# A change to a kernel

A Trainium2 kernel in Tile. Each change is traced through the code before it is run; then its result is given, and at the end why.

## The kernel

This version passes the check below. Parts that the changes do not touch are left out, as marked.

~~~python
from collections import deque
from contextlib import ExitStack
import concourse.bass as bass
import concourse.tile as tile
from concourse import mybir
from concourse.bass import ts
from concourse.masks import make_identity
from concourse._compat import with_exitstack
FP = mybir.dt.float32
BF = mybir.dt.bfloat16
I32 = mybir.dt.int32
AF = mybir.ActivationFunctionType
ALU = mybir.AluOpType
AX = mybir.AxisListType
PSUM = bass.MemoryType.PSUM
P = 128
QB = 512
SUPPRESS = 20.0
EPS = 1e-5
def spans(total, step):
    return [(a, min(step, total - a)) for a in range(0, total, step)]
# ... lines 22 to 27 stand in the diff
    NQ = S // P
    NC = C // P
    NCT = CT // P
    NB = S // QB
    QT = QB // P
    TCH = spans(T, P)
    NT = len(TCH)
    TBK = spans(T, 512)
    NK = len(TBK)
    TAIL, NTAIL = TBK[-1]
    masked_names = ["L0_xattn_", "L2_xattn_", "L3_xattn_"]
    NP = 17
    const = ctx.enter_context(tc.tile_pool(name="const", bufs=1))
    weights = ctx.enter_context(tc.tile_pool(name="weights", bufs=2))
    heads = ctx.enter_context(tc.tile_pool(name="heads", bufs=2))
    probs = ctx.enter_context(tc.tile_pool(name="probs", bufs=NP))
    work = ctx.enter_context(tc.tile_pool(name="work", bufs=2))
    small = ctx.enter_context(tc.tile_pool(name="small", bufs=2))
    dram = ctx.enter_context(tc.tile_pool(name="dram", bufs=1, space=bass.MemoryType.DRAM))
    ps_s = ctx.enter_context(tc.tile_pool(name="ps_s", bufs=2, space=PSUM))
    ps_b = ctx.enter_context(tc.tile_pool(name="ps_b", bufs=1, space=PSUM))
    ps_o = ctx.enter_context(tc.tile_pool(name="ps_o", bufs=1, space=PSUM))
    ps_m = ctx.enter_context(tc.tile_pool(name="ps_m", bufs=1, space=PSUM))
# ... lines 51 to 57 stand in the diff
            out=x_sb[:, a : a + n, :],
            in_=x[0, a * P : (a + n) * P, :].rearrange("(n p) c -> p n c", p=P),
        )
    xT_dram = [dram.tile([NB, P, NC, QB], FP, name=f"xT{l}") for l in range(4)]
    ctxT_dram = dram.tile([NK, P, NCT, 512], FP, name="ctxT")
    NL = len(masked_names)
    NTOK = 4 * NL
    def token_numbers():
        idx = const.tile([P, NTOK], I32, name="tok_idx")
        for l, name in enumerate(masked_names):
            for s, which in ((0, "A"), (2, "B")):
                nc.sync.dma_start(
                    out=idx[:, 4 * l + s : 4 * l + s + 2],
                    in_=t[name + "token_indices_" + which]
# ... lines 72 to 81 stand in the diff
        pos = probs.tile([P, N], FP, name="p")
        nc.gpsimd.iota(
            pos[:, :NT], pattern=[[P, NT]], base=0, channel_multiplier=1,
            allow_small_or_imprecise_dtypes=True,
        )
        nc.gpsimd.iota(
            pos[:, NT:], pattern=[[1, NTAIL]], base=TAIL, channel_multiplier=0,
# ... lines 89 to 91 left out
        def across(v):
            return v.rearrange("p (j o) -> p j o", o=1).to_broadcast(square)
        def along(v):
            return v.rearrange("p (o i) -> p o i", o=1).to_broadcast(square)
        before = probs.tile(square, FP, name="p")
        nc.gpsimd.memset(before, 1.0)
        nc.gpsimd.affine_select(
            before, before, pattern=[[1, NTOK], [-1, NTOK]], compare_op=ALU.is_gt, fill=0.0,
            base=0, channel_multiplier=0,
        )
# ... lines 102 to 126 stand in the diff
        def at_positions(v):
            return v.rearrange("p (n o) -> p n o", o=1).to_broadcast(wide)
        test = probs.tile(wide, FP, name="p")
# ... lines 130 to 146 stand in the diff
        n = TBK[i][1]
        nc.sync.dma_start(out=ct[:, :, :n], in_=ctxT_dram[i, :, :, :n])
        return ct
    def first_context_slice(i):
        ct = work.tile([P, NCT, 512], FP, name="ct")
        for c in range(4 * i, min(4 * i + 4, NT)):
            a, n = TCH[c]
            rows = probs.tile([P, CT], FP, name="p")
            nc.gpsimd.indirect_dma_start(
                out=rows[:n, :], out_offset=None, in_=cond[0],
                in_offset=bass.IndirectOffsetOnAxis(ap=src_rows[:n, c : c + 1], axis=0),
# ... lines 158 to 169 stand in the diff
    MX, RA, RB, RE = 0, 3, 6, 9
    HALVES = (0, 64)
    max_keys = const.tile([P, P], BF, name="max_keys")
    tail_keys = [const.tile([P, NTAIL], BF, name=f"tail_keys{l}") for l in range(NL)]
    max_cols = const.tile([P, QT, P], FP, name="max_cols")
    bias_rows = const.tile([P, S], BF, name="bias_rows")
    def three_parts(src, shape, put):
# ... lines 177 to 195 stand in the diff
            three_parts(masks[:, m, :], [NQ], lambda i: parts[:, 3 * m + i, :])
# ... lines 197 to 234 stand in the diff
    for name in masked_names:
        bo_of.append(const.tile([P, C], FP, name="bo_" + name))
        nc.gpsimd.dma_start(
            out=bo_of[-1],
            in_=t[name + "bo"].rearrange("(o c) -> o c", o=1).to_broadcast((P, C)),
# ... lines 240 to 249 left out
    class Block:
        pass
    class Masked:
        BLOCKS, HEADS = 8, 2
        SUBS = [(0, 1)]
        def __init__(self, l):
            self.l, self.name = l, masked_names[l]
        def load(self, n):
            u = Block()
            u.layer, u.n = self, n
# ... lines 260 to 290 stand in the diff
                    u.pv = ps_m.tile([P, 4, P], FP, name="pm")
# ... lines 292 to 328 stand in the diff
            pass
    class Grouped:
        BLOCKS, HEADS = 4, 2
        SUBS = [(0, 1), (2, 3)]
        name = "L1_xattn_"
        OWN = 32
        Q_PARTS = (0, 0, 0, 1, 1, 1, 2, 2)
        K_PARTS = (0, 1, 2, 0, 1, 2, 0, 1)
        def stackers(self, kind, parts):
            both = [const.tile([P, 4, 8, 16], BF, name=f"{kind}{x}") for x in "ab"]
# ... lines 339 to 347 left out
        def load(self, n):
            u = Block()
            u.layer, u.n = self, n
            if n == 0:
                self.sel_q = self.stackers("sel_q", self.Q_PARTS)
                self.sel_k = self.stackers("sel_k", self.K_PARTS)
                self.last_q = const.tile([P, 2, P], BF, name="last_q")
                self.last_k = const.tile([P, 4, P], BF, name="last_k")
                nc.gpsimd.memset(self.last_q, 0.0)
                nc.gpsimd.memset(self.last_k, 0.0)
                for h, r in enumerate(HALVES):
                    to = slice(r + self.OWN, r + self.OWN + 16)
                    for i in range(2):
                        j = 64 + 16 * self.SUBS[i][h]
                        nc.gpsimd.tensor_copy(self.last_q[:, i, to], ident[:, j : j + 16])
                    for g in range(4):
                        j = 64 + 16 * g
                        nc.gpsimd.tensor_copy(self.last_k[:, g, to], ident[:, j : j + 16])
                self.wk = weights.tile([P, NCT, 2, 64], FP, name="wk")
                self.wv = weights.tile([P, NCT, 64], FP, name="wv")
                for half in range(2):
                    nc.sync.dma_start(
                        out=self.wk[:, :, half, :],
                        in_=t[self.name + "wk"].rearrange("(k p) f -> p k f", p=P),
                    )
                nc.sync.dma_start(
                    out=self.wv, in_=t[self.name + "wv"].rearrange("(k p) f -> p k f", p=P)
                )
            u.wq = weights.tile([P, NC, 2, 64], FP, name="wq")
            for half in range(2):
                nc.sync.dma_start(
# ... lines 379 to 435 stand in the diff
                if k1 == NCT:
                    self.split(u.pk[:, :n], self.ka[:, a : a + n], self.kb[:, a : a + n], 1.0)
            def stacked(a, n):
                self.stack(
                    u.k8[:, a : a + n], self.sel_k, u.n, self.ka[:, a : a + n],
                    self.kb[:, a : a + n],
# ... lines 442 to 452 stand in the diff
                first, last = 4 * i, min(4 * i + 4, NT) - 1
                if c == first:
                    u.pv = ps_m.tile([P, 4, 64], FP, name="pm")
# ... lines 456 to 468 stand in the diff
                        nc.gpsimd.tensor_copy(
# ... lines 470 to 487 stand in the diff
            if unit.sub == 0:
                xt = unit.load_x()
# ... lines 490 to 496 stand in the diff
                    if k == NC - 1:
                        u.qab = heads.tile([P, 2, QB], BF, name="q")
                        self.split(unit.pq, u.qab[:, 0, :], u.qab[:, 1, :], 16 ** -0.5)
                found.append([lambda k=k: queries(k) for k in range(NC)])
            def stacked(h):
                if h == 0:
                    unit.q8 = work.tile([P, 2, QB], BF, name="q8", bufs=3)
                self.stack(
                    unit.q8[:, h, :], self.sel_q, unit.pair[h], u.qab[:, 0, :], u.qab[:, 1, :]
# ... lines 506 to 538 stand in the diff
    def new_rows_groups(l, b):
        layer, found = layers[l], []
        for q in range(b * QT, (b + 1) * QT):
            def thunk(q=q):
                if q == b * QT:
                    layer.before(b)
                    layer.xt = work.tile([P, NC, QB], FP, name="xT")
                layer.transpose_x(layer.xt, q)
                if q == b * QT + QT - 1:
                    nc.sync.dma_start(out=xT_dram[l][b], in_=layer.xt)
            found.append([thunk])
        return found
    class Unit:
        def __init__(self, l, u, b, sub):
            self.l, self.u, self.b, self.sub = l, u, b, sub
            self.layer = u.layer
            self.pair = self.layer.SUBS[sub]
            self.masked = isinstance(self.layer, Masked)
            self.p = [None] * NT
        @staticmethod
        def rows(h):
            return slice(64 * h, 64 * h + 64)
        def load_x(self):
            xt = work.tile([P, NC, QB], FP, name="xT")
            nc.sync.dma_start(out=xt, in_=xT_dram[self.l][self.b])
            return xt
# ... lines 565 to 567 left out
            else:
                self.grouped_scores(c, spare)
        def masked_scores(self, c):
            a, m = TCH[c]
# ... lines 572 to 595 stand in the diff
            s = spare()
            full = QT * (NK - 1)
            if i < full:
                q, k = divmod(i, NK - 1)
                todo = [(q, *TBK[k], 0)]
            else:
# ... lines 602 to 615 stand in the diff
                )
        def maxima(self, h):
            if h == 0:
                self.ntop = small.tile([P, 2, QT], FP, name="ntop")
# ... lines 620 to 662 stand in the diff
                elif c:
                    nc.gpsimd.tensor_tensor(self.sums[:m], self.sums[:m], p[:m], ALU.add)
# ... lines 665 to 680 stand in the diff
            if c == 0:
# ... lines 682 to 694 stand in the diff
        def denominators(self, q0):
            if q0 == 0:
                self.pd = ps_m.tile([P, QT, 2], FP, name="pm")
# ... lines 698 to 727 stand in the diff
        def finish_groups(self):
            halves = range(0, QT, 2)
            return [[lambda q0=q0: self.denominators(q0) for q0 in halves]] + [
                [lambda q0=q0: self.project(q0)] for q0 in halves
            ]
    blocks = [(l, n) for l, layer in enumerate(layers) for n in range(layer.BLOCKS)]
    tok = token_numbers()
    made = {(0, 0): layers[0].load(0)}
    src_rows, src_tail = key_order(tok)
    def run(groups):
        for group in groups:
            for piece in group:
# ... lines 740 to 754 stand in the diff
        for b in range(NB):
            for sub in range(len(layers[l].SUBS)):
                units.append((i, b, sub))
    of = {}
    def unit_of(k):
        if k not in of:
            i, b, sub = units[k]
            of[k] = Unit(blocks[i][0], made[blocks[i]], b, sub)
        return of[k]
    class Pieces:
        def __init__(self):
            self.now, self.urgent, self.fill = deque(), deque(), deque()
        def pop(self):
            if not self.now:
                queue = self.urgent or self.fill
                if not queue:
                    return
                self.now.extend(queue.popleft())
            self.now.popleft()()
        def close(self):
            while self.now:
                self.now.popleft()()
        def flush(self, queue):
            self.close()
            while queue:
                run([queue.popleft()])
# ... lines 781 to 786 stand in the diff
        l, n = blocks[i + 1]
# ... lines 788 to 804 stand in the diff
        if n + 1 < layers[l].BLOCKS or not of[k].last:
            return
        if l + 1 < len(layers):
            pieces.urgent.extend(new_rows_groups(l + 1, b))
            return
        def store():
            for q in range(b * QT, (b + 1) * QT):
                nc.sync.dma_start(out=out[0, ts(q, P), :], in_=x_sb[:, q, :])
        pieces.urgent.append([store])
    DELAY, LAG = 2, 1
    N = len(units) * NT
    turn = 0
    run(unit_of(0).layer.unit_groups(unit_of(0)))
    for step in range(N + NT + DELAY + LAG):
        ka, ca = divmod(step, NT)
        kb, cb = divmod(step - NT - DELAY, NT)
        kv, cv = divmod(step - NT - DELAY - LAG, NT)
        scoring = unit_of(ka) if ka < len(units) else None
        exping = of[kb] if 0 <= kb < len(units) else None
        valuing = of[kv] if 0 <= kv < len(units) else None
        if scoring and ca == 0:
# ... lines 826 to 831 stand in the diff
                ahead = units[ka + 1]
                pieces.flush(pieces.urgent)
        three = not (scoring and scoring.masked) and not (exping and exping.masked)
        def spare():
            nonlocal turn
            turn += 1
            if three and turn % 3 == 0:
                return ps_b.tile([P, 2, QB], FP, name="b")
            return ps_s.tile([P, 2, QB], FP, name="s")
# ... lines 841 to 846 left out
        top = of[ka - 1] if ka and ca < 2 and ka - 1 < len(units) else None
# ... lines 848 to 850 left out
        if top and ca == 1:
            pieces.close()
            top.maxima_rows()
        if valuing:
            valuing.values(cv)
        if top and ca == 0:
            top.maxima(1)
        if top and ca == 1:
            top.maxima_spread()
# ... lines 860 to 865 stand in the diff
        if not top:
            pieces.pop()
            if pieces.left() > 4 * NT:
                pieces.pop()
    pieces.flush(pieces.urgent)
_PARTS = {
    "L0_xattn_": ["Wq", "Wk", "Wv", "Wo", "bo", "token_indices_A", "token_indices_B"],
    "L1_xattn_": ["wq", "wk", "wv", "wo", "norm_w"],
    "L2_xattn_": ["Wq", "Wk", "Wv", "Wo", "bo", "token_indices_A", "token_indices_B"],
# ... lines 875 to 897 left out
~~~

## The check

Each version is built for the chip and then run in the instruction-level simulator with its race detector on. The run must end, and the outputs must be finite and agree with the reference within bounds. A version can fail by a data race, a semaphore race, a deadlock, NaN or inf, wrong values, a read of memory that it has not written, or a refusal by the build. The simulator fills memory that was never written with NaN and refuses most reads of bytes that still belong to an earlier tile. Tile gives a tile its slot at its first write; tiles of one tag take their slots in the order in which the code first writes them, while other ready work may be reordered; a deadlock over slots is found when the kernel is built. The race detector takes semaphore waits and drains, with what follows from them, as order. Queue order serves between TensorE's matmuls and transposes, except in the row-tile case below; on another engine it does not order a compute instruction's write after an earlier compute instruction's read, whatever the distance. It also counts as data races, when nothing orders them, two engines on one PSUM bank and 32-partition quadrant, reads included; two matmuls from different row tiles of one tiling mode into one bank and quadrant; and two Pool instructions in which different Q7 cores both read or both write the same 16 partitions, the cores being counted from each operand's start partition. A wait on an engine's compute instruction covers its earlier compute instructions. Most reads of SBUF or PSUM bytes last written under another tensor's name are refused, padding included.

## Change 1, to the kernel above

~~~diff
--- before.py
+++ after.py
@@ -22,6 +22,12 @@
 @with_exitstack
 def tile_cross_attention_stack(ctx: ExitStack, tc: tile.TileContext, t: dict, out: bass.AP):
     nc = tc.nc
+    class InOrder:
+        def __init__(self, engine):
+            self.engine = engine
+        def __getattr__(self, name):
+            return lambda *a, **k: tc.keep_in_program_order(getattr(self.engine, name)(*a, **k))
+    tensor, vector, scalar = InOrder(nc.tensor), InOrder(nc.vector), InOrder(nc.scalar)
     x, cond = t["x"], t["ctx_2048"]
     _, S, C = x.shape
     _, T, CT = cond.shape
@@ -51,7 +57,7 @@
     ident = const.tile([P, P], FP, name="ident")
     make_identity(nc, ident)
     ones = const.tile([P, 1], FP, name="ones")
-    nc.vector.memset(ones, 1.0)
+    vector.memset(ones, 1.0)
     x_sb = const.tile([P, NQ, C], FP, name="x_sb")
     for a, n in spans(NQ, 4):
         nc.scalar.dma_start(
@@ -72,10 +78,10 @@
                     .rearrange("(o s) -> o s", o=1).to_broadcast((P, 2)),
                 )
         tok = const.tile([P, NTOK], FP, name="tok")
-        nc.vector.tensor_copy(tok, idx)
+        vector.tensor_copy(tok, idx)
         wrap = small.tile([P, NTOK], FP, name="wrap", bufs=1)
-        nc.vector.tensor_scalar(wrap, tok, 0.0, float(T), ALU.is_lt, ALU.mult)
-        nc.vector.tensor_tensor(tok, tok, wrap, ALU.add)
+        vector.tensor_scalar(wrap, tok, 0.0, float(T), ALU.is_lt, ALU.mult)
+        vector.tensor_tensor(tok, tok, wrap, ALU.add)
         return tok
     def key_order(tok):
         N = NT + NTAIL
@@ -102,25 +108,25 @@
         pair = probs.tile(square, FP, name="p")
         first = const.tile([P, NTOK], FP, name="first")
         keep = small.tile([P, NTOK], FP, name="keep", bufs=1)
-        nc.vector.tensor_tensor(pair, across(tok), along(tok), ALU.is_equal)
-        nc.vector.tensor_tensor(pair, pair, before, ALU.mult)
-        nc.vector.tensor_reduce(first, pair, AX.X, ALU.max)
-        nc.vector.tensor_scalar(first, first, 0.0, None, ALU.is_equal)
-        nc.vector.scalar_tensor_tensor(first, tok, 0.0, first, ALU.is_ge, ALU.mult)
-        nc.vector.scalar_tensor_tensor(first, tok, float(T), first, ALU.is_lt, ALU.mult)
+        vector.tensor_tensor(pair, across(tok), along(tok), ALU.is_equal)
+        vector.tensor_tensor(pair, pair, before, ALU.mult)
+        vector.tensor_reduce(first, pair, AX.X, ALU.max)
+        vector.tensor_scalar(first, first, 0.0, None, ALU.is_equal)
+        vector.scalar_tensor_tensor(first, tok, 0.0, first, ALU.is_ge, ALU.mult)
+        vector.scalar_tensor_tensor(first, tok, float(T), first, ALU.is_lt, ALU.mult)
         rank = const.tile([P, NTOK], FP, name="rank")
-        nc.vector.tensor_tensor(pair, along(tok), across(tok), ALU.is_lt)
-        nc.vector.tensor_tensor(pair, pair, along(first), ALU.mult)
-        nc.vector.tensor_reduce(rank, pair, AX.X, ALU.add)
+        vector.tensor_tensor(pair, along(tok), across(tok), ALU.is_lt)
+        vector.tensor_tensor(pair, pair, along(first), ALU.mult)
+        vector.tensor_reduce(rank, pair, AX.X, ALU.add)
         count = small.tile([P, 1], FP, name="count", bufs=1)
-        nc.vector.tensor_reduce(count, first, AX.X, ALU.add)
+        vector.tensor_reduce(count, first, AX.X, ALU.add)
         where = small.tile([P, NTOK], FP, name="where", bufs=1)
-        nc.vector.tensor_tensor(where, tok, rank, ALU.subtract)
-        nc.vector.tensor_tensor(where, where, first, ALU.mult)
-        nc.vector.tensor_scalar(keep, first, -4.0 * T, 4.0 * T, ALU.mult, ALU.add)
-        nc.vector.tensor_tensor(where, where, keep, ALU.add)
+        vector.tensor_tensor(where, tok, rank, ALU.subtract)
+        vector.tensor_tensor(where, where, first, ALU.mult)
+        vector.tensor_scalar(keep, first, -4.0 * T, 4.0 * T, ALU.mult, ALU.add)
+        vector.tensor_tensor(where, where, keep, ALU.add)
         mine = small.tile([P, NTOK], FP, name="mine", bufs=1)
-        nc.vector.tensor_tensor(mine, tok, first, ALU.mult)
+        vector.tensor_tensor(mine, tok, first, ALU.mult)
         wide = [P, N, NTOK]
         def tokens_of(v):
             return v.rearrange("p (o j) -> p o j", o=1).to_broadcast(wide)
@@ -130,17 +136,17 @@
         src = const.tile([P, N], FP, name="src")
         spec = probs.tile([P, N], FP, name="p")
         place = probs.tile([P, N], FP, name="p")
-        nc.vector.tensor_tensor(test, at_positions(pos), tokens_of(where), ALU.is_ge)
-        nc.vector.tensor_reduce(src, test, AX.X, ALU.add)
-        nc.vector.tensor_tensor(src, src, pos, ALU.add)
-        nc.vector.tensor_scalar(place, pos, count, float(T), ALU.add, ALU.subtract)
-        nc.vector.scalar_tensor_tensor(src, place, 0.0, src, ALU.is_lt, ALU.mult)
-        nc.vector.tensor_tensor(test, at_positions(place), tokens_of(rank), ALU.is_equal)
-        nc.vector.tensor_tensor(test, test, tokens_of(mine), ALU.mult)
-        nc.vector.tensor_reduce(spec, test, AX.X, ALU.add)
-        nc.vector.tensor_tensor(src, src, spec, ALU.add)
+        vector.tensor_tensor(test, at_positions(pos), tokens_of(where), ALU.is_ge)
+        vector.tensor_reduce(src, test, AX.X, ALU.add)
+        vector.tensor_tensor(src, src, pos, ALU.add)
+        vector.tensor_scalar(place, pos, count, float(T), ALU.add, ALU.subtract)
+        vector.scalar_tensor_tensor(src, place, 0.0, src, ALU.is_lt, ALU.mult)
+        vector.tensor_tensor(test, at_positions(place), tokens_of(rank), ALU.is_equal)
+        vector.tensor_tensor(test, test, tokens_of(mine), ALU.mult)
+        vector.tensor_reduce(spec, test, AX.X, ALU.add)
+        vector.tensor_tensor(src, src, spec, ALU.add)
         rows = const.tile([P, NT], I32, name="src_rows")
-        nc.vector.tensor_copy(rows, src[:, :NT])
+        vector.tensor_copy(rows, src[:, :NT])
         return rows, src[:, NT:]
     def context_slice(i):
         ct = work.tile([P, NCT, 512], FP, name="ct")
@@ -158,12 +164,12 @@
             )
             pt = ps_s.tile([P, NCT, P], FP, name="s")
             for k in range(NCT):
-                nc.tensor.transpose(pt[:, k, :n], rows[:n, ts(k, P)], ident[:n, :n])
+                tensor.transpose(pt[:, k, :n], rows[:n, ts(k, P)], ident[:n, :n])
             to = ct[:, :, a - 512 * i : a - 512 * i + n]
             if c % 2:
-                nc.vector.tensor_copy(to, pt[:, :, :n])
+                vector.tensor_copy(to, pt[:, :, :n])
             else:
-                nc.scalar.copy(to, pt[:, :, :n])
+                scalar.copy(to, pt[:, :, :n])
         n = TBK[i][1]
         nc.sync.dma_start(out=ctxT_dram[i, :, :, :n], in_=ct[:, :, :n])
         return ct
@@ -177,19 +183,19 @@
         rest = src
         for i in range(2):
             part = small.tile([P, *shape], BF, name=f"part{i}")
-            nc.vector.tensor_copy(part, rest)
-            nc.vector.tensor_copy(put(i), part)
+            vector.tensor_copy(part, rest)
+            vector.tensor_copy(put(i), part)
             less = small.tile([P, *shape], FP, name=f"less{i}")
-            nc.vector.tensor_tensor(less, rest, part, ALU.subtract)
+            vector.tensor_tensor(less, rest, part, ALU.subtract)
             rest = less
-        nc.vector.tensor_copy(put(2), rest)
+        vector.tensor_copy(put(2), rest)
     def token_rows():
         masks = probs.tile([P, 2, NQ], FP, name="p")
         with nc.allow_non_contiguous_dma(reason="2048 values of a mask, once"):
             nc.sync.dma_start(out=masks[:, 0, :], in_=t["mask_S_fk1"].rearrange("(n p) -> p n", p=P))
             nc.sync.dma_start(out=masks[:, 1, :], in_=t["mask_S_fk0"].rearrange("(n p) -> p n", p=P))
-        nc.vector.tensor_scalar(masks, masks, -1.0, 1.0, ALU.mult, ALU.add)
-        nc.vector.tensor_scalar(masks, masks, -SUPPRESS, None, ALU.mult)
+        vector.tensor_scalar(masks, masks, -1.0, 1.0, ALU.mult, ALU.add)
+        vector.tensor_scalar(masks, masks, -SUPPRESS, None, ALU.mult)
         nc.gpsimd.memset(max_cols, 0.0)
         parts = probs.tile([P, 6, NQ], FP, name="p")
         for m in range(2):
@@ -197,38 +203,38 @@
         row_of = small.tile([P, 3], FP, name="row_of", bufs=1)
         for j, (r0, r1) in enumerate(((MX, RA), (RA, RB), (RB, RE))):
             for h in HALVES:
-                nc.vector.tensor_reduce(
+                vector.tensor_reduce(
                     row_of[h : h + 64, j : j + 1], ident[h : h + 64, h + r0 : h + r1], AX.X, ALU.add
                 )
         for b in range(NB):
             for h in HALVES:
-                nc.vector.tensor_copy(
+                vector.tensor_copy(
                     max_cols[:, :, h + RA : h + RE],
                     parts[:, :, b * QT : (b + 1) * QT].rearrange("p r q -> p q r"),
                 )
             pt = ps_m.tile([P, QT, P], FP, name="pm")
             for q in range(QT):
-                nc.tensor.transpose(pt[:, q, :], max_cols[:, q, :], ident)
-            nc.vector.tensor_copy(bias_rows[:, ts(b, QB)], pt.rearrange("p a b -> p (a b)"))
+                tensor.transpose(pt[:, q, :], max_cols[:, q, :], ident)
+            vector.tensor_copy(bias_rows[:, ts(b, QB)], pt.rearrange("p a b -> p (a b)"))
         nc.gpsimd.memset(max_cols, 0.0)
-        nc.vector.memset(max_keys, 0.0)
+        vector.memset(max_keys, 0.0)
         for h in HALVES:
-            nc.vector.memset(max_keys[h : h + RA, :], 1.0)
+            vector.memset(max_keys[h : h + RA, :], 1.0)
         for l in range(NL):
             marks = probs.tile([P, 2, NTAIL], FP, name="p")
             for to, j in ((0, 0), (1, 2)):
-                nc.vector.tensor_scalar(
+                vector.tensor_scalar(
                     marks[:, to, :], src_tail, tok[:, 4 * l + j : 4 * l + j + 1], None,
                     ALU.is_equal,
                 )
-                nc.vector.scalar_tensor_tensor(
+                vector.scalar_tensor_tensor(
                     marks[:, to, :], src_tail, tok[:, 4 * l + j + 1 : 4 * l + j + 2],
                     marks[:, to, :], ALU.is_equal, ALU.max,
                 )
             only = probs.tile([P, NTAIL], FP, name="p")
-            nc.vector.tensor_tensor(only, marks[:, 0, :], marks[:, 1, :], ALU.is_gt)
-            nc.vector.tensor_scalar(tail_keys[l], only, row_of[:, 1:2], row_of[:, 0:1], ALU.mult, ALU.add)
-            nc.vector.scalar_tensor_tensor(
+            vector.tensor_tensor(only, marks[:, 0, :], marks[:, 1, :], ALU.is_gt)
+            vector.tensor_scalar(tail_keys[l], only, row_of[:, 1:2], row_of[:, 0:1], ALU.mult, ALU.add)
+            vector.scalar_tensor_tensor(
                 tail_keys[l], marks[:, 1, :], row_of[:, 2:3], tail_keys[l], ALU.mult, ALU.add
             )
     bo_of = []
@@ -260,31 +266,33 @@
             u.wq = weights.tile([P, NC, P], FP, name="wq")
             u.wk = weights.tile([P, NCT, P], FP, name="wk")
             u.wv = weights.tile([P, NCT, P], FP, name="wv")
-            u.wo = weights.tile([P, C], FP, name="wo")
             for to, w in ((u.wq, "Wq"), (u.wk, "Wk"), (u.wv, "Wv")):
                 nc.sync.dma_start(
                     out=to,
                     in_=t[self.name + w][:, ts(n, P)].rearrange("(k p) f -> p k f", p=P),
                 )
-            nc.sync.dma_start(out=u.wo, in_=t[self.name + "Wo"][ts(n, P), :])
             return u
+        def load_wo(self, u):
+            u.wo = weights.tile([P, C], FP, name="wo")
+            nc.sync.dma_start(out=u.wo, in_=t[self.name + "Wo"][ts(u.n, P), :])
         def wo(self, u, sub):
             return u.wo
         def key_groups(self, u, slices):
             def begin():
                 u.kT = heads.tile([P, T], FP, name="kT")
+            def begin_values():
                 u.v = heads.tile([P, NT, P], FP, name="v")
             def keys(i, k0, k1):
                 a, n = TBK[i]
                 if k0 == 0:
                     u.pk = ps_m.tile([P, 512], FP, name="pm")
                 for k in range(k0, k1):
-                    nc.tensor.matmul(
+                    tensor.matmul(
                         u.pk[:, :n], u.wk[:, k, :], slices[i][:, k, :n],
                         start=(k == 0), stop=(k == NCT - 1),
                     )
                 if k1 == NCT:
-                    nc.scalar.copy(u.kT[:, a : a + n], u.pk[:, :n])
+                    scalar.copy(u.kT[:, a : a + n], u.pk[:, :n])
             def values(i, c):
                 first, last = 4 * i, min(4 * i + 4, NT) - 1
                 if c == first:
@@ -292,37 +300,37 @@
                 a, m = TCH[c]
                 a -= 512 * i
                 for k in range(NCT):
-                    nc.tensor.matmul(
+                    tensor.matmul(
                         u.pv[:m, c - first, :], slices[i][:, k, a : a + m], u.wv[:, k, :],
                         start=(k == 0), stop=(k == NCT - 1),
                     )
                 if c == last:
                     n = last + 1 - first
-                    nc.scalar.copy(u.v[:m, first : first + n, :], u.pv[:m, :n, :])
-            found = [[begin]]
+                    scalar.copy(u.v[:m, first : first + n, :], u.pv[:m, :n, :])
+            first, second = [[begin]], [[begin_values]]
             for i in range(NK):
-                found.append([lambda i=i: keys(i, 0, 2), lambda i=i: keys(i, 2, NCT)])
-                found.append(
+                first.append([lambda i=i: keys(i, 0, 2), lambda i=i: keys(i, 2, NCT)])
+                second.append(
                     [lambda i=i, c=c: values(i, c) for c in range(4 * i, min(4 * i + 4, NT))]
                 )
-            return found
+            return first, second
         def unit_groups(self, unit):
             xt = unit.load_x()
             def queries(k):
                 if k == 0:
                     unit.pq = ps_m.tile([P, QB], FP, name="pm")
-                nc.tensor.matmul(
+                tensor.matmul(
                     unit.pq, unit.u.wq[:, k, :], xt[:, k, :], start=(k == 0), stop=(k == NC - 1)
                 )
                 if k == NC - 1:
                     unit.q = heads.tile([P, QB], FP, name="q")
-                    nc.scalar.mul(unit.q, unit.pq, 64 ** -0.5)
+                    scalar.mul(unit.q, unit.pq, 64 ** -0.5)
             return [[lambda k=k: queries(k) for k in range(NC)]]
         def transpose_x(self, xt, q):
             pt = ps_m.tile([P, NC, P], FP, name="pm")
             for k in range(NC):
-                nc.tensor.transpose(pt[:, k, :], x_sb[:, q, ts(k, P)], ident)
-            nc.scalar.copy(xt[:, :, ts(q % QT, P)], pt)
+                tensor.transpose(pt[:, k, :], x_sb[:, q, ts(k, P)], ident)
+            scalar.copy(xt[:, :, ts(q % QT, P)], pt)
             bo = bo_of[self.l]
             nc.gpsimd.tensor_tensor(x_sb[:, q, :], x_sb[:, q, :], bo, ALU.add)
         def before(self, b):
@@ -379,57 +387,60 @@
                     out=u.wq[:, :, half, :],
                     in_=t[self.name + "wq"][:, ts(n, 64)].rearrange("(k p) f -> p k f", p=P),
                 )
+            return u
+        def load_wo(self, u):
             u.wo_of = weights.tile([P, 2, C], FP, name="wo")
             nc.gpsimd.memset(u.wo_of, 0.0)
             for i in range(2):
                 for h, r in enumerate(HALVES):
-                    j = 64 * n + 16 * self.SUBS[i][h]
+                    j = 64 * u.n + 16 * self.SUBS[i][h]
                     nc.sync.dma_start(
                         out=u.wo_of[r : r + 16, i, :], in_=t[self.name + "wo"][j : j + 16, :]
                     )
-            return u
         def wo(self, u, sub):
             return u.wo_of[:, sub, :]
         def split(self, src, a, b, scale):
             top = slice(64, P)
-            nc.scalar.mul(a, src, scale)
+            scalar.mul(a, src, scale)
             rest = work.tile([P, 512], FP, name="rest", bufs=1)
             less = rest[top, : src.shape[1]]
-            nc.vector.scalar_tensor_tensor(
+            vector.scalar_tensor_tensor(
                 less, src[top], scale, a[top], ALU.mult, ALU.subtract
             )
-            nc.vector.tensor_copy(a[top], less)
-            nc.vector.tensor_tensor(b[top], less, a[top], ALU.subtract)
+            vector.tensor_copy(a[top], less)
+            vector.tensor_tensor(b[top], less, a[top], ALU.subtract)
         def stack(self, dst, sel, j, a, b):
             n = a.shape[1]
             ps = ps_m.tile([P, 512], FP, name="pm")
-            nc.tensor.matmul(
+            tensor.matmul(
                 ps[:, :n], sel[0][:, j].rearrange("p t d -> p (t d)"), a, start=True, stop=False
             )
-            nc.tensor.matmul(
+            tensor.matmul(
                 ps[:, :n], sel[1][64:, j].rearrange("p t d -> p (t d)"), b[64:],
                 start=False, stop=True,
             )
-            nc.vector.tensor_copy(dst, ps[:, :n])
+            vector.tensor_copy(dst, ps[:, :n])
         def key_groups(self, u, slices):
             def begin():
                 kT = heads.tile([P, T], FP, name="kT")
                 both = kT[:, :].bitcast(BF)
                 u.k8, u.k9 = both[:, :T], both[:, T:]
+                if u.n == 0:
+                    self.ka = heads.tile([P, T], BF, name="ka", bufs=1)
+                    self.kb = heads.tile([P, T], BF, name="kb", bufs=1)
+            def begin_values():
                 u.v = heads.tile([P, NT, P], FP, name="v")
                 nc.gpsimd.memset(u.v, 0.0)
                 for r in HALVES:
                     nc.gpsimd.memset(u.v[:, :, r + 16 : r + 17], 1.0)
                 if u.n == 0:
-                    self.ka = heads.tile([P, T], BF, name="ka", bufs=1)
-                    self.kb = heads.tile([P, T], BF, name="kb", bufs=1)
                     self.vs = heads.tile([P, NT, 64], FP, name="vs", bufs=1)
             def keys(i, k0, k1):
                 a, n = TBK[i]
                 if k0 == 0:
                     u.pk = ps_m.tile([P, 512], FP, name="pm")
                 for k in range(k0, k1):
-                    nc.tensor.matmul(
+                    tensor.matmul(
                         u.pk[:, :n], self.wk[:, k].rearrange("p h d -> p (h d)"),
                         slices[i][:, k, :n], start=(k == 0), stop=(k == NCT - 1),
                     )
@@ -442,11 +453,11 @@
                 )
             def last(a, n):
                 ps = ps_m.tile([P, 512], FP, name="pm")
-                nc.tensor.matmul(
+                tensor.matmul(
                     ps[:, :n], self.last_k[64:, u.n, :], self.kb[64:, a : a + n],
                     start=True, stop=True,
                 )
-                nc.scalar.activation(
+                scalar.activation(
                     u.k9[:, a : a + n], ps[:, :n], AF.Identity, bias=one_row
                 )
             def values(i, c):
@@ -456,13 +467,13 @@
                 a, m = TCH[c]
                 a -= 512 * i
                 for k in range(NCT):
-                    nc.tensor.matmul(
+                    tensor.matmul(
                         u.pv[:m, c - first, :], slices[i][:, k, a : a + m], self.wv[:, k, :],
                         start=(k == 0), stop=(k == NCT - 1),
                     )
                 if c == last:
                     n = last + 1 - first
-                    nc.scalar.copy(self.vs[:m, first : first + n, :], u.pv[:m, :n, :])
+                    scalar.copy(self.vs[:m, first : first + n, :], u.pv[:m, :n, :])
             def spread():
                 for r in HALVES:
                     for c0, n, m in ((0, NT - 1, P), (NT - 1, 1, TCH[-1][1])):
@@ -470,18 +481,17 @@
                             u.v[:m, c0 : c0 + n, r : r + 16],
                             self.vs[:m, c0 : c0 + n, ts(u.n, 16)],
                         )
-            found = [[begin]]
+            first, second = [[begin]], [[begin_values]]
             if u.n == 0:
                 for i in range(NK):
-                    found.append([lambda i=i: keys(i, 0, 2), lambda i=i: keys(i, 2, NCT)])
-                    found.append(
+                    first.append([lambda i=i: keys(i, 0, 2), lambda i=i: keys(i, 2, NCT)])
+                    second.append(
                         [lambda i=i, c=c: values(i, c) for c in range(4 * i, min(4 * i + 4, NT))]
                     )
-            found.append([spread])
             for a, n in TBK:
-                found.append([lambda a=a, n=n: stacked(a, n)])
-                found.append([lambda a=a, n=n: last(a, n)])
-            return found
+                first.append([lambda a=a, n=n: stacked(a, n)])
+                first.append([lambda a=a, n=n: last(a, n)])
+            return first, second + [[spread]]
         def unit_groups(self, unit):
             u = unit.u
             found = []
@@ -490,7 +500,7 @@
                 def queries(k):
                     if k == 0:
                         unit.pq = ps_m.tile([P, QB], FP, name="pm")
-                    nc.tensor.matmul(
+                    tensor.matmul(
                         unit.pq, u.wq[:, k].rearrange("p h d -> p (h d)"), xt[:, k, :],
                         start=(k == 0), stop=(k == NC - 1),
                     )
@@ -506,33 +516,33 @@
                 )
             def last():
                 ps = ps_m.tile([P, QB], FP, name="pm")
-                nc.tensor.matmul(
+                tensor.matmul(
                     ps, self.last_q[64:, unit.sub, :], u.qab[64:, 1, :], start=True, stop=True
                 )
                 unit.max_rows = work.tile([P, QB], BF, name="max_rows", bufs=3)
-                nc.scalar.copy(unit.max_rows, ps)
+                scalar.copy(unit.max_rows, ps)
             return found + [[lambda: stacked(0)], [lambda: stacked(1)], [last]]
         def before(self, b):
             squares = small.tile([P, QT], FP, name="squares")
             for q in range(QT):
                 sq = work.tile([P, C], FP, name="xrow")
-                nc.scalar.activation(
+                scalar.activation(
                     sq, x_sb[:, b * QT + q, :], AF.Square, accum_out=squares[:, q : q + 1]
                 )
             rms = small.tile([P, QT], FP, name="rms")
-            nc.vector.tensor_scalar(rms, squares, 1.0 / C, EPS, ALU.mult, ALU.add)
-            nc.scalar.activation(rms, rms, AF.Sqrt)
+            vector.tensor_scalar(rms, squares, 1.0 / C, EPS, ALU.mult, ALU.add)
+            scalar.activation(rms, rms, AF.Sqrt)
             self.inv = small.tile([P, QT], FP, name="inv")
-            nc.vector.reciprocal(self.inv, rms)
+            vector.reciprocal(self.inv, rms)
         def transpose_x(self, xt, q):
             xn = work.tile([P, C], FP, name="xrow")
             r = q % QT
-            nc.vector.tensor_scalar(xn, x_sb[:, q, :], self.inv[:, r : r + 1], None, ALU.mult)
+            vector.tensor_scalar(xn, x_sb[:, q, :], self.inv[:, r : r + 1], None, ALU.mult)
             pt = ps_m.tile([P, NC, P], FP, name="pm")
             for k in range(NC):
-                nc.tensor.transpose(pt[:, k, :], xn[:, ts(k, P)], ident)
+                tensor.transpose(pt[:, k, :], xn[:, ts(k, P)], ident)
             for k in range(NC):
-                nc.vector.tensor_scalar(
+                vector.tensor_scalar(
                     xt[:, k, ts(q % QT, P)], pt[:, k, :], normw[:, k : k + 1], None, ALU.mult
                 )
     layers = [Masked(0), Grouped(), Masked(1), Masked(2)]
@@ -572,24 +582,24 @@
             s = ps_s.tile([P, 2, QB], FP, name="s")
             for h in range(2):
                 r = self.rows(h)
-                nc.tensor.matmul(
+                tensor.matmul(
                     s[:m, h, :], self.u.kT[r, a : a + m], self.q[r, :],
                     start=True, stop=(a != TAIL),
                 )
             if a == TAIL:
                 for h in range(2):
                     r = self.rows(h)
-                    nc.tensor.matmul(
+                    tensor.matmul(
                         s[:m, h, :], tail_keys[self.layer.l][r, :], bias_rows[r, ts(self.b, QB)],
                         start=False, stop=True,
                     )
             p = self.p[c] = probs.tile([P, 2, QB], FP, name="p")
-            nc.scalar.copy(p[:m], s[:m])
+            scalar.copy(p[:m], s[:m])
             if c == 1:
                 self.top = work.tile([P, 2, QB], FP, name="top", bufs=1)
-                nc.vector.tensor_tensor(self.top, s, self.p[0], ALU.max)
+                vector.tensor_tensor(self.top, s, self.p[0], ALU.max)
             elif c:
-                nc.vector.tensor_tensor(self.top[:m], s[:m], self.top[:m], ALU.max)
+                vector.tensor_tensor(self.top[:m], s[:m], self.top[:m], ALU.max)
         def grouped_scores(self, i, spare):
             if i == 0:
                 self.top = small.tile([P, 2, QT, NK], FP, name="row_top")
@@ -602,14 +612,14 @@
                 todo = [(q, TAIL, NTAIL, q * NTAIL) for q in range(QT)]
             for q, a, n, at in todo:
                 for h in range(2):
-                    nc.tensor.matmul(
+                    tensor.matmul(
                         s[:, h, at : at + n], self.q8[:, h, ts(q, P)], self.u.k8[:, a : a + n],
                         start=True, stop=True,
                     )
             if i < full:
-                nc.vector.tensor_reduce(self.top[:, :, q, k : k + 1], s, AX.X, ALU.max)
+                vector.tensor_reduce(self.top[:, :, q, k : k + 1], s, AX.X, ALU.max)
             else:
-                nc.vector.tensor_reduce(
+                vector.tensor_reduce(
                     self.top[:, :, :, NK - 1],
                     s[:, :, : QT * NTAIL].rearrange("p h (q k) -> p h q k", k=NTAIL),
                     AX.X, ALU.max,
@@ -620,43 +630,43 @@
             if self.masked:
                 pt = ps_m.tile([P, QT, P], FP, name="pm")
                 for q in range(QT):
-                    nc.tensor.transpose(pt[:, q, :], self.top[:, h, ts(q, P)], ident)
-                nc.vector.tensor_reduce(self.ntop[:, h, :], pt, AX.X, ALU.max, negate=True)
+                    tensor.transpose(pt[:, q, :], self.top[:, h, ts(q, P)], ident)
+                vector.tensor_reduce(self.ntop[:, h, :], pt, AX.X, ALU.max, negate=True)
             elif h == 0:
-                nc.vector.tensor_reduce(self.ntop, self.top, AX.X, ALU.max, negate=True)
+                vector.tensor_reduce(self.ntop, self.top, AX.X, ALU.max, negate=True)
             if h == 1:
                 by_half = max_cols.rearrange("p q (h c) -> p h q c", h=2)
                 three_parts(self.ntop, [2, QT], lambda i: by_half[:, :, :, MX + i])
         def maxima_rows(self):
             pt = ps_m.tile([P, QT, P], FP, name="pm")
             for q in range(QT):
-                nc.tensor.transpose(pt[:, q, :], max_cols[:, q, :], ident)
+                tensor.transpose(pt[:, q, :], max_cols[:, q, :], ident)
             rows = pt.rearrange("p a b -> p (a b)")
             if self.masked:
                 self.max_rows = work.tile([P, QB], BF, name="max_rows", bufs=3)
-                nc.scalar.copy(self.max_rows, rows)
+                scalar.copy(self.max_rows, rows)
             else:
                 for r in HALVES:
-                    nc.vector.tensor_copy(self.max_rows[r : r + RA, :], rows[r : r + RA, :])
+                    vector.tensor_copy(self.max_rows[r : r + RA, :], rows[r : r + RA, :])
         def maxima_spread(self):
             if not self.masked:
                 return
             self.less = ps_b.tile([P, 2, QB], FP, name="b")
             for h in range(2):
                 r = self.rows(h)
-                nc.tensor.matmul(
+                tensor.matmul(
                     self.less[:, h, :], max_keys[r, :], self.max_rows[r, :], start=True, stop=True
                 )
         def subtract(self, c):
             if self.masked:
                 m = TCH[c][1]
-                nc.vector.tensor_tensor(self.p[c][:m], self.p[c][:m], self.less[:m], ALU.add)
+                vector.tensor_tensor(self.p[c][:m], self.p[c][:m], self.less[:m], ALU.add)
         def exp(self, c, spare):
             u = self.u
             a, m = TCH[c]
             if self.masked:
                 p = self.p[c]
-                nc.scalar.activation(p[:m], p[:m], AF.Exp)
+                scalar.activation(p[:m], p[:m], AF.Exp)
                 if c == 1:
                     self.sums = work.tile([P, 2, QB], FP, name="sums")
                     nc.gpsimd.tensor_tensor(self.sums, self.p[0], p, ALU.add)
@@ -665,16 +675,16 @@
                 return
             s = spare()
             for h in range(2):
-                nc.tensor.matmul(
+                tensor.matmul(
                     s[:m, h, :], u.k8[:, a : a + m], self.q8[:, h, :], start=True, stop=False
                 )
             for h in range(2):
                 r = self.rows(h)
-                nc.tensor.matmul(
+                tensor.matmul(
                     s[:m, h, :], u.k9[r, a : a + m], self.max_rows[r, :], start=False, stop=True
                 )
             p = self.p[c] = probs.tile([P, 2, QB], FP, name="p")
-            nc.scalar.activation(p[:m], s[:m], AF.Exp)
+            scalar.activation(p[:m], s[:m], AF.Exp)
         def values(self, c):
             u = self.u
             _, m = TCH[c]
@@ -682,13 +692,13 @@
                 self.po = ps_o.tile([P, QB], FP, name="po")
             for h in range(2):
                 r = self.rows(h)
-                nc.tensor.matmul(
+                tensor.matmul(
                     self.po[r, :], u.v[:m, c, r], self.p[c][:m, h, :],
                     start=(c == 0), stop=(c == NT - 1),
                 )
             if c == NT - 1:
                 self.oT = work.tile([P, QB], FP, name="oT", bufs=1)
-                nc.scalar.copy(self.oT, self.po)
+                scalar.copy(self.oT, self.po)
         @property
         def last(self):
             return self.sub == len(self.layer.SUBS) - 1
@@ -698,30 +708,30 @@
             for q in range(q0, q0 + 2):
                 if self.masked:
                     for h in range(2):
-                        nc.tensor.matmul(
+                        tensor.matmul(
                             self.pd[:, q, h : h + 1], self.sums[:, h, ts(q, P)], ones,
                             start=True, stop=True,
                         )
                 else:
-                    nc.tensor.matmul(
+                    tensor.matmul(
                         self.pd[:, q, :], self.oT[:, ts(q, P)], den_rows, start=True, stop=True
                     )
             if q0 + 2 == QT:
                 self.rden = small.tile([P, QT, 2], FP, name="rden")
-                nc.vector.reciprocal(self.rden, self.pd)
+                vector.reciprocal(self.rden, self.pd)
         def project(self, q0):
             wo = self.layer.wo(self.u, self.sub)
             py = ps_s.tile([P, 2, 2, C], FP, name="s")
             for h in range(2):
                 r = self.rows(h)
                 for q in range(2):
-                    nc.tensor.matmul(
+                    tensor.matmul(
                         py[:, h, q, :], self.oT[r, ts(q0 + q, P)], wo[r, :], start=True, stop=True
                     )
             for q in range(2):
                 to = x_sb[:, self.b * QT + q0 + q, :]
                 for h in range(2):
-                    nc.vector.scalar_tensor_tensor(
+                    vector.scalar_tensor_tensor(
                         to, py[:, h, q, :], self.rden[:, q0 + q, h : h + 1], to,
                         ALU.mult, ALU.add,
                     )
@@ -740,15 +750,13 @@
                 piece()
     for b in range(NB):
         run(new_rows_groups(0, b))
-    first_keys = None
     slices = []
-    found = deque()
+    found = layers[0].key_groups(made[0, 0], slices)
     for i in range(NK):
         slices.append(first_context_slice(i))
-        if not found:
-            found.extend(layers[0].key_groups(made[0, 0], slices))
-            run([found.popleft()])
-        run([found.popleft(), found.popleft()])
+        for groups in found:
+            run(groups[(i + 1 if i else 0) : i + 2])
+    layers[0].load_wo(made[0, 0])
     token_rows()
     units = []
     for i, (l, n) in enumerate(blocks):
@@ -781,6 +789,7 @@
         def left(self):
             return len(self.now) + sum(map(len, self.urgent)) + sum(map(len, self.fill))
     pieces = Pieces()
+    later = deque()
     def start_block(i):
         if i + 1 == len(blocks):
             return
@@ -788,17 +797,18 @@
         layer = layers[l]
         nxt = made[l, n] = layer.load(n)
         slices = {}
-        def load(i):
-            slices[i] = context_slice(i)
-        groups = layer.key_groups(nxt, slices)
-        if isinstance(layer, Masked) or n == 0:
-            for j in range(NK):
-                groups[1 + 2 * j] = [lambda j=j: load(j)] + groups[1 + 2 * j]
-            load0 = groups[1].pop(0)
-            load1 = groups[3].pop(0)
-            load0()
-            load1()
-        pieces.fill.extend(groups)
+        def with_slices(groups):
+            if isinstance(layer, Masked) or n == 0:
+                def load(j):
+                    slices[j] = context_slice(j)
+                for j in range(NK):
+                    groups[max(j, 0)].append(lambda j=j: load(j))
+            return groups
+        first, second = layer.key_groups(nxt, slices)
+        grouped = i and not isinstance(layers[blocks[i - 1][0]], Masked)
+        (later if grouped else pieces.fill).extend(with_slices(first))
+        later.append([lambda: layer.load_wo(nxt)])
+        later.extend(with_slices(second))
     def after(k):
         i, b, _ = units[k]
         l, n = blocks[i]
@@ -826,6 +836,8 @@
             i, b, sub = units[ka]
             if b == 0 and sub == 0:
                 pieces.flush(pieces.urgent)
+                pieces.fill.extend(later)
+                later.clear()
                 pieces.flush(pieces.fill)
                 start_block(i)
             if ka + 1 < len(units):
@@ -860,6 +872,9 @@
         if valuing and cv == NT - 1:
             pieces.urgent.extend(valuing.finish_groups())
             after(kv)
+        if scoring and ca == 4 and units[ka - 1][:1] == units[ka][:1] != units[ka - 2][:1]:
+            pieces.fill.extend(later)
+            later.clear()
         if scoring and ca == 2 and ka + 1 < len(units):
             ahead = unit_of(ka + 1)
             pieces.urgent.extend(ahead.layer.unit_groups(ahead))
~~~

### Trace

1. The diff in order.
 - `InOrder` wraps `nc.tensor`, `nc.vector` and `nc.scalar`; each call passes through `tc.keep_in_program_order`.
 - Most hunks rename `nc.vector.` to `vector.` and so on, with operands unchanged.
 - Masked and Grouped: the `wo` load (tag "wo", weights, bufs=2) moves from `load` to `load_wo`.
 - `key_groups` returns `first` (kT, keys, stacking) and `second` (v, values, spread). `ka`/`kb` stay in `begin`; `vs` moves to `begin_values`.
 - Startup runs both lists slice by slice.
 - `start_block` puts `ct` loads in both lists and parks some groups in `later`.
 - `later` is released at `ca == 4` of a block's second unit, or at the next block's first step.

2. Renames. Operands, engines and dtypes are the same as before, so no operand rule is newly met. DMA and gpsimd calls stay outside the wrapper. The real new constraint is this: if a tile's first write stands in program order before the last reader of the tile whose slot it needs, that reader can no longer be pulled ahead where it, or work it waits for, is queued behind that write on a pinned engine. Each rotating tag needs this test.

3. Sizes. `py` is `[P, 2, 2, C]` in tag "s" beside `[P, 2, QB]` (4 KiB), which fits C = 256 and NC = 2. T is not printed. `NP = 17` against NT+4 live p tiles suggests NT = 13 and NK = 4; that is taken as an estimate.

4. Tag "p". A Masked unit k's p[c] is written at step kNT+c and last read by `values` at kNT+c+NT+3. Scoring at step s needs the slot of step s-17, whose values ran at s-17+16 = s-1. That precedes it. From Grouped to Masked, at ca=1 of the second masked unit, NT+2 = 15 masked tiles and two grouped tiles are live: 17. Slots come from a free pool, so the count suffices.

5. Tag "kT", bufs=2. While block i with first unit f is being scored, kT(i+1) needs the slot of kT(i-1). A masked kT is read only in `masked_scores`, which ended at step fNT-1, before `start_block(i)`. A grouped k8/k9 is read in `exp` until (f-1)NT+NT-1+NT+2 = (f+1)NT+1, at unit f+1, ca=1. Could the new `begin` come too early? `grouped = i and not isinstance(layers[blocks[i - 1][0]], Masked)` sends it to `later`, released at ca=4. For i=0 the value is 0, so it goes to fill, and no block precedes. Closed on all four kinds of transition.

6. Tag "v". The last `values` of unit f-1 is at (f+1)NT+2, ca=2. `begin_values` is always in `later`, so it comes at ca=4 or after.

7. Tag "wo". `finish_groups` of f-1 enter urgent at ca=2 of f+1. `load_wo(nxt)` enters fill at ca=4, and `queue = self.urgent or self.fill` empties urgent first. So both projects are traced before wo(i+1) is first written. Block 0 gets its `wo` from `layers[0].load_wo(made[0, 0])`, before any project. Later blocks get it at the latest in the flush at the next block's first step. Every `u.wo` or `u.wo_of` therefore exists before use.

8. The release condition. At ka=1, `units[0][:1] == units[1][:1]`, and `units[-1]` is the last block, so it fires. At ka=0, `units[-1][:1]` differs from `units[0][:1]`, so it does not. At f+1 of a middle block it fires once; at f+2, `units[ka-2]` is in the same block, so it does not.

9. Tag "ct", bufs=2. With NK=4, `with_slices` gives [begin, load0], [keys0, load1], [keys1, load2], [keys2, load3], [keys3]. Load2 takes the slot of ct0, whose keys0 reads are earlier. `second` repeats this: its load0 needs ct2's slot, read in keys2. Does `slices` still hold the right tile when `values` runs? `second` is queued after `first`, so each `slices[j]` is reassigned before its values. Lambdas bind j, and the dictionary is made per call. For Grouped n>0 nothing is loaded.

10. Startup. `groups[(i + 1 if i else 0) : i + 2]` gives 0:2, then 2:3, 3:4, 4:5, in each of the two lists. Slice i is made just before. Indices are in bounds and ct tiles are read before two further ones are written.

11. Weights. wq(i+1) replaces wq(i-1), last read by the query groups of block i-1's units, which are flushed before. wk and wv of i-1 were read while block i-2 was scored (block 0's at startup). L1's `self.wv` is loaded for n=0 and stays until L2; only its n=0 values read it. `vs` is written in n=0's `second`, which precedes every n≥1 `spread`.

12. PSUM tag "pm", bufs=1. A group half done when maxima allocate `pt` would now jam TensorE. At ca=0, `flush(urgent)` begins with `close()`, and no pop comes before `maxima(1)`. At ca=1 `pieces.close()` stands before `maxima_rows`. The last unit has no unit ahead, so that flush is missing. Its urgent work from ca=2 of the unit before is 4 finish pieces, one store and 2 queries: 7, against 11 pops. Fill is empty in the last block. The line calling `maxima(0)` is left out; the verdict does not lean on it.

13. Other single tiles. `top` is read at ca=0 by `maxima(1)` and rewritten at ca=1. `oT` is written at ca=2 and its projects are flushed before the next ca=0; in the tail, 13 pops cover 5 pieces. `less` is written at ca=1 after that step's exp of the preceding unit's last chunk, and its subtract must precede that exp. `three` is false whenever a masked unit scores or exps, so `spare` leaves "b" alone then.

14. Tags of two or three. `xT`: `load_x` takes one and `layer.xt` the other, both drained by the flush. `sums`: unit k's is read before k+2's is written at unit k+3, ca=3. `max_rows` and `q8` with bufs=3: for Grouped units, unit k's last exp is at k+2, ca=1, and k+3's is written at ca≥2 of k+2. `rows`, `rest` and `part` tiles are read within their own piece.

15. Weighing. No tag was found whose new tile is first written before the old one's last reader, so the order constraint closes no cycle. Values keep their sources, and no new bytes are read unwritten. The riskiest access is the v and wo reuse by block i+1, closed by the `ca == 4` release into fill behind urgent. What remains open is the left-out step lines and the builder call itself. The forecast is that this version passes.

Verdict before the run: it passes the check (chance of passing: 85 in 100).

### Result

The version passed the check.

## Why change 1 passed

A near version deadlocked:

~~~text
DeadlockException: Deadlock detected!
Tile wk_17643 (needed by I-17646, InstDMACopy from kernel.py::270) is waiting for a slot of tag 'wk' (without tag= or offset=, a tile's tag is its name) of pool 'weights' (bufs=2); all of that tag's slots are held by wk_14502, wk_16601.
Tile ct_15009 (needed by I-15010, InstDMACopy from kernel.py::154) is waiting for a slot of tag 'ct' (without tag= or offset=, a tile's tag is its name) of pool 'work' (bufs=2); all of that tag's slots are held by ct_14713, ct_14753.
[cut]
~~~

From that version to this one:

~~~diff
--- before.py
+++ after.py
@@ -806,5 +806,6 @@
             return groups
         first, second = layer.key_groups(nxt, slices)
-        pieces.fill.extend(with_slices(first))
+        grouped = i and not isinstance(layers[blocks[i - 1][0]], Masked)
+        (later if grouped else pieces.fill).extend(with_slices(first))
         later.append([lambda: layer.load_wo(nxt)])
         later.extend(with_slices(second))
~~~

The easiest place to break is tag "kT" of pool `heads`, `bufs=2`, when block i+1's keys are made while the block before the current one was Grouped. Its `u.k8` and `u.k9`, views of one kT tile, are still read by `exp` up to `ca == 1` of the current block's second unit.

Scalar and tensor work now goes through `tc.keep_in_program_order`. If the new kT's first write (`scalar.copy(u.kT...` or a `stacked` copy) is traced earlier, it needs a slot that only later `exp` work frees, and that work includes scalar activations queued behind the scalar copy. Behind a `stacked` copy, which is vector work, it is the matmuls that stall: the next one needs the single 'pm' tile that the copy has not released, and the `exp` matmuls are queued behind it.

`(later if grouped else pieces.fill).extend(with_slices(first))` holds those groups until `ca == 4`, after the last such read. A Masked predecessor reads `kT` only in `masked_scores`, which has ended, so block i+1's groups may then go straight to fill.

The near version put `first` into fill always and deadlocked. Its message names waits on 'ct' and 'wk' and is cut before any kT line. Likely these are followers: key matmuls stall, `ct` tiles are not released, and later loads pile up. The slot rule comes from the check and the message; the order constraint from `InOrder`.

The trace in hindsight. Step 5 decided it: last k8/k9 read at (f+1)NT+1, that is `ca` 1, against release at `ca` 4. Step 8 confirms that the release fires once per block, and steps 6 and 7 cover `v` and `wo`. The counts recompute: 17 live "p" tiles, 7 pieces against 11 pops, 13 pops against 5 pieces. They rest on the estimates NT = 13 and NC = 2, since T and C are not printed. The pass settles the open doubts on `maxima(0)`, the left-out step lines and the builder call for this build and simulator run only; a chip run is not run.

To carry over. When engine work is pinned to program order, check for each rotating tag that the new tile's first write is traced after the last reader of the tile whose slot it takes, separately for each kind of preceding block.
